# A change to a kernel

A Trainium2 kernel in Tile for eight cores. Each change is traced through the code before it is run; then its result is given, and at the end why.

## The inputs

From the reference program:

~~~python
kernel_name = 'mk_recurrent_d1_jaxref_r8_1856e0'
~~~

The reference program's inputs, by name, type and shape, before any split over the cores:

~~~text
L0_attn_x: bfloat16 [2, 1024, 512]
L0_attn_w_qkv: bfloat16 [1536, 512]
L0_attn_b_qkv: bfloat16 [1536]
L0_attn_w_out: bfloat16 [512, 512]
L0_attn_b_out: bfloat16 [512]
L0_ffn_w_gate: bfloat16 [8, 170, 64]
L0_ffn_w_up: bfloat16 [8, 170, 64]
L0_ffn_w_down: bfloat16 [8, 64, 170]
~~~

## The kernel

This version passes the check below.

~~~python
import numpy as np
import ml_dtypes
import concourse.bass as bass
import concourse.tile as tile
from concourse import mybir
from concourse.masks import make_identity
BF = mybir.dt.bfloat16
F32 = mybir.dt.float32
AF = mybir.ActivationFunctionType
ALU = mybir.AluOpType
AX = mybir.AxisListType
def input_shard_spec():
    return {"L0_attn_x": ("core_a", None, None)}
def _oct_struct():
    triples = [(1, 2, 3), (1, 4, 5), (1, 7, 6), (2, 4, 6), (2, 5, 7), (3, 4, 7), (3, 6, 5)]
    s = np.zeros((8, 8, 8), np.int64)
    s[0, 0, 0] = 1
    for i in range(1, 8):
        s[0, i, i] = 1
        s[i, 0, i] = 1
        s[i, i, 0] = -1
    for a, b, c in triples:
        for x, y, z in ((a, b, c), (b, c, a), (c, a, b)):
            s[x, y, z] = 1
            s[y, x, z] = -1
    return s
OCT = _oct_struct()
def _sign(i, k):
    return int(OCT[i ^ k, i, k])
def _tables():
    bf = ml_dtypes.bfloat16
    pos = np.arange(1024, dtype=np.float64)
    kal = np.zeros((4, 5, 4, 2, 1024), np.float32)
    qal = np.zeros((4, 5, 4, 2, 1024), np.float32)
    for r in range(4):
        for g in range(2):
            for j in range(4):
                v = (2.0 ** (-(8 * r + 2 * j + g + 1) / 4.0)) * pos
                a1 = v.astype(bf).astype(np.float64)
                a2 = (v - a1).astype(bf).astype(np.float64)
                a3 = (v - a1 - a2).astype(bf).astype(np.float64)
                kal[r, 0, j, g] = 1.0
                kal[r, 1, j, g] = a1
                kal[r, 2, j, g] = a2
                kal[r, 3, j, g] = a3
                kal[r, 4, j, g] = 1.0
                qal[r, 1:4, j, g] = 1.0
                qal[r, 4, j, g] = -v
    signs = np.zeros((128, 4), np.float32)
    for v, (s0, s1) in enumerate(((1, 1), (1, -1), (-1, 1), (-1, -1))):
        signs[:64, v] = s0
        signs[64:, v] = s1
    mk = np.zeros((128, 640), np.float32)
    for p in range(128):
        mk[p, 385 + p : 512] = -1e30
        mk[p, 512 : 512 + p] = -1e30
    return kal.astype(bf), qal.astype(bf), signs, mk.astype(bf)
VAR = {(1, 1): 0, (1, -1): 1, (-1, 1): 2, (-1, -1): 3}
def kernel(tc, ins, outs):
    nc = tc.nc
    x = ins["L0_attn_x"]
    wqkv = ins["L0_attn_w_qkv"]
    bqkv = ins["L0_attn_b_qkv"]
    wout = ins["L0_attn_w_out"]
    bout = ins["L0_attn_b_out"]
    wg, wu, wd = ins["L0_ffn_w_gate"], ins["L0_ffn_w_up"], ins["L0_ffn_w_down"]
    out = outs[0]
    kal_np, qal_np, signs_np, mk_np = _tables()
    t_kal = nc.inline_tensor(kal_np, name="t_kal")
    t_qal = nc.inline_tensor(qal_np, name="t_qal")
    t_signs = nc.inline_tensor(signs_np, name="t_signs")
    t_mk = nc.inline_tensor(mk_np, name="t_mk")
    groups = [list(range(8))]
    with (
        tc.sbuf_pool(name="const", bufs=1) as cp,
        tc.sbuf_pool(name="work", bufs=2) as wp,
        tc.sbuf_pool(name="pexp", bufs=12) as pp,
        tc.psum_pool(name="ps_s", bufs=5) as ps_s,
        tc.psum_pool(name="ps_o", bufs=1) as ps_o,
        tc.psum_pool(name="ps_m", bufs=2) as ps_m,
    ):
        pid = nc.sync.partition_id()
        r4 = pid % 4
        xt = cp.tile([128, 8, 512], BF, name="xt")
        xv = x[0].rearrange("(t p) d -> p t d", p=128)
        nc.sync.dma_start(out=xt[:, 0:2], in_=xv[:, 0:2])
        nc.scalar.dma_start(out=xt[:, 2:4], in_=xv[:, 2:4])
        nc.sync.dma_start(out=xt[:, 4:6], in_=xv[:, 4:6])
        nc.scalar.dma_start(out=xt[:, 6:8], in_=xv[:, 6:8])
        wq3 = cp.tile([128, 3, 512], BF, name="wq3")
        nc.sync.dma_start(
            out=wq3[:], in_=wqkv.rearrange("(k r) c -> r k c", k=3)[bass.ds(r4 * 128, 128)]
        )
        b3 = cp.tile([128, 3, 1], BF, name="b3")
        nc.sync.dma_start(
            out=b3[:], in_=bqkv.rearrange("(k r o) -> r k o", k=3, o=1)[bass.ds(r4 * 128, 128)]
        )
        mk = cp.tile([128, 640], BF, name="mk")
        nc.sync.dma_start(out=mk[:], in_=t_mk[:])
        ident = cp.tile([128, 128], BF, name="ident")
        eps = cp.tile([128, 1], F32, name="eps")
        nc.gpsimd.memset(eps[:], 1e-5)
        mhalf = cp.tile([128, 4], F32, name="mhalf")
        nc.gpsimd.memset(mhalf[:], -0.5)
        warm = cp.tile([128, 1], F32, name="warm")
        nc.scalar.activation(warm[:], eps[:], AF.Exp)
        make_identity(nc, ident[:])
        kaug = cp.tile([128, 2, 1024], BF, name="kaug")
        nc.gpsimd.memset(kaug[:].rearrange("p g q -> p (g q)").bitcast(F32), 0.0)
        qp = cp.tile([128, 2, 4, 1024], BF, name="qp")
        zeros = cp.tile([128, 512], BF, name="zeros")
        nc.vector.memset(zeros[:].bitcast(F32), 0.0)
        nc.vector.memset(qp[:, 0].rearrange("p j q -> p (j q)").bitcast(F32), 0.0)
        nc.gpsimd.memset(qp[:, 1].rearrange("p j q -> p (j q)").bitcast(F32), 0.0)
        wgu = cp.tile([85, 2, 2, 8, 64], BF, name="wgu")
        for m, w in enumerate((wg, wu)):
            for h in range(2):
                nc.sync.dma_start(out=wgu[:, m, h], in_=w.rearrange("j (h p) d -> h p j d", h=2)[h])
        wdn = cp.tile([128, 4, 170], BF, name="wdn")
        nc.sync.dma_start(out=wdn[:], in_=wd.rearrange("(t j) d o -> (j d) t o", j=2))
        nc.sync.dma_start(
            out=kaug[0:20], in_=t_kal[bass.ds(r4, 1)].rearrange("o r j g q -> (o r j) g q")
        )
        for j in range(4):
            nc.sync.dma_start(
                out=qp[j : 17 + j : 4, :, j],
                in_=t_qal[bass.ds(r4, 1)].rearrange("o r j g q -> (o r) j g q")[:, j],
            )
        signs = cp.tile([128, 4], F32, name="signs")
        nc.sync.dma_start(out=signs[:], in_=t_signs[:])
        ones_f = cp.tile([128, 128], F32, name="ones_f")
        nc.gpsimd.memset(ones_f[:], 1.0)
        ones_r = cp.tile([128, 128], BF, name="ones_r")
        nc.gpsimd.memset(ones_r[:], 0.0)
        nc.gpsimd.memset(ones_r[0:1, :], 1.0)
        mt = cp.tile([128, 8, 2, 128], BF, name="mt")
        nc.gpsimd.memset(mt[:].rearrange("p t g c -> p (t g c)").bitcast(F32), 0.0)
        vv = cp.tile([128, 8, 8, 18], BF, name="vv")
        nc.gpsimd.memset(vv[:, :, :, 16:18], 1.0)
        bias = cp.tile([128, 4], F32, name="bias")
        def st_tile(shape, dt):
            return ps_s.tile(shape, dt, name="st", tag="s")
        def s_tile(shape, dt):
            return ps_s.tile(shape, dt, name="s", tag="s")
        def m_tile(shape, dt):
            return ps_m.tile(shape, dt, name="m", tag="m")
        rr = [0]
        def h_tile(shape, dt):
            rr[0] ^= 1
            return (s_tile if rr[0] else st_tile)(shape, dt)
        mv = cp.tile([128, 8, 2], F32, name="mv")
        rstd = cp.tile([128, 8], F32, name="rstd")
        nmr = cp.tile([128, 8], F32, name="nmr")
        xn = cp.tile([128, 8, 512], BF, name="xn")
        xnT = cp.tile([128, 4, 1024], BF, name="xnT")
        xoT = cp.tile([128, 4, 4, 256], BF, name="xoT")
        def ln_stats(ts):
            for t in ts:
                st6 = wp.tile([128, 6], F32, name="st6", tag="st6", bufs=4)
                nc.vector.bn_stats(out=st6[:], in_=xt[:, t])
                nc.vector.bn_aggr(out=mv[:, t], in_=st6[:])
        def ln_rstd(a, b):
            ve = wp.tile([128, b - a], F32, name="ve", tag="ve")
            nc.vector.tensor_scalar(ve[:], mv[:, a:b, 1], 1e-5, None, op0=ALU.add)
            nc.gpsimd.tensor_tensor(rstd[:, a:b], ve[:], mhalf[:, 0 : b - a], op=ALU.pow)
        def ln_norm(a, b):
            nc.vector.scalar_tensor_tensor(
                out=nmr[:, a:b], in0=mv[:, a:b, 0], scalar=-1.0, in1=rstd[:, a:b], op0=ALU.mult, op1=ALU.mult
            )
            for t in range(a, b):
                nc.vector.tensor_scalar(
                    xn[:, t], xt[:, t], rstd[:, t : t + 1], nmr[:, t : t + 1], op0=ALU.mult, op1=ALU.add
                )
        busy = ps_o.tile([128, 512], F32, name="busy", tag="ops")
        def keep_warm(n):
            for _ in range(n):
                nc.tensor.matmul(busy[:], zeros[:, 0:128], zeros[:], start=True, stop=True)
        def xT(t):
            if t == 6:
                ps = ps_o.tile([128, 2, 4, 128], BF, name="busy2", tag="ops")
            else:
                ps = s_tile([128, 2, 4, 128], BF)
            for u in range(2):
                for c in range(4):
                    nc.tensor.transpose(ps[:, u, c], xn[:, t + u, 128 * c : 128 * c + 128], ident[:])
            return ps
        wqkT = cp.tile([128, 2, 4, 128], BF, name="wqkT")
        wvT = cp.tile([128, 4, 128], BF, name="wvT")
        def weight_turns():
            perm = ident[:].rearrange("p (j g d) -> p g d j", j=4, g=2)
            for kind in (0, 1):
                ps = h_tile([128, 4, 128], F32)
                for c in range(4):
                    nc.tensor.matmul(
                        ps[:, c].rearrange("p (g d j) -> p g d j", g=2, j=4), wq3[:, kind, 128 * c : 128 * c + 128], perm,
                        start=True, stop=True,
                    )
                nc.scalar.copy(wqkT[:, kind], ps[:])
            permc = cp.tile([128, 128], BF, name="permc")
            nc.gpsimd.tensor_copy(permc[:].rearrange("p (g d j) -> p g d j", g=2, j=4), perm)
            ps = h_tile([128, 2], F32)
            nc.tensor.matmul(ps[:], permc[:], b3[:, 0:2].rearrange("p k o -> p (k o)"), start=True, stop=True)
            nc.scalar.copy(bias[:, 0:2], ps[:])
            nc.scalar.mul(bias[:, 3:4], ps[:, 0:1], 0.25)
            nc.gpsimd.tensor_copy(bias[:, 2:3], b3[:, 2])
            ps = h_tile([128, 4, 128], BF)
            for c in range(4):
                nc.tensor.transpose(ps[:, c], wq3[:, 2, 128 * c : 128 * c + 128], ident[:])
            nc.scalar.copy(wvT[:], ps[:])
        qd = cp.tile([128, 2, 1024], BF, name="qd")
        def proj_k(hf):
            cs = slice(512 * hf, 512 * hf + 512)
            ps = h_tile([128, 512], F32)
            for c in range(4):
                nc.tensor.matmul(ps[:], wqkT[:, 1, c], xnT[:, c, cs], start=(c == 0), stop=(c == 3))
            for g in range(2):
                gs = slice(64 * g, 64 * g + 64)
                if g == 0 or hf == 1:
                    nc.scalar.activation(kaug[64:128, g, cs], ps[gs], AF.Identity, bias=bias[gs, 1:2])
                else:
                    nc.vector.tensor_scalar(kaug[64:128, g, cs], ps[gs], bias[gs, 1:2], None, op0=ALU.add)
        def proj_q(hf):
            cs = slice(512 * hf, 512 * hf + 512)
            ps = h_tile([128, 512], F32)
            for c in range(4):
                nc.tensor.matmul(ps[:], wqkT[:, 0, c], xnT[:, c, cs], start=(c == 0), stop=(c == 3))
            for g in range(2):
                gs = slice(64 * g, 64 * g + 64)
                if g == 0 or hf == 1:
                    nc.scalar.activation(qd[64:128, g, cs], ps[gs], AF.Identity, bias=bias[gs, 3:4], scale=0.25)
                else:
                    nc.vector.tensor_scalar(
                        qd[64:128, g, cs], ps[gs], bias[gs, 0:1], 0.25, op0=ALU.add, op1=ALU.mult
                    )
            for j in range(4):
                eng = (nc.sync, nc.gpsimd)[j % 2]
                eng.dma_start(out=qp[64 + j : 128 : 4, :, j, cs], in_=qd[64 + j : 128 : 4, :, cs])
        def proj_v(hf):
            ps = h_tile([128, 4, 128], F32)
            for u in range(4):
                t = 4 * hf + u
                for c in range(4):
                    nc.tensor.matmul(
                        ps[:, u], xnT[:, c, 128 * t : 128 * t + 128], wvT[:, c], start=(c == 0), stop=(c == 3)
                    )
            nc.scalar.copy(
                vv[:, 4 * hf : 4 * hf + 4, :, 0:16], ps[:].rearrange("p u (h d) -> p u h d", h=8)
            )
        def turn(t, eng):
            ps = xT(t)
            eng(xnT[:, :, 128 * t : 128 * t + 256].rearrange("p c (u q) -> p u c q", u=2), ps[:])
        def own_dma(hf):
            if hf == 0:
                nc.sync.dma_start(out=xoT[:, :, 0, 0:128], in_=xnT[:, :, bass.ds(r4 * 128, 128)])
                return
            for i in range(2):
                nc.sync.dma_start(
                    out=xoT[:, :, 0, 128 + 64 * i : 192 + 64 * i], in_=xnT[:, :, bass.ds(768 - 256 * i + r4 * 64, 64)]
                )
        sums = cp.tile([128, 3], F32, name="sums")
        nc.gpsimd.memset(sums[:], 0.0)
        junk = cp.tile([128, 1024], BF, name="junk")
        mean = cp.tile([128, 3], F32, name="mean")
        thr = cp.tile([128, 3], F32, name="thr")
        inv = cp.tile([128, 3], F32, name="inv")
        off = cp.tile([128, 1], F32, name="off")
        nc.gpsimd.memset(off[:], -192.0)
        shift = cp.tile([128, 1], F32, name="shift")
        nc.gpsimd.memset(shift[:], 192.0)
        prod = cp.tile([128, 2], F32, name="prod")
        zhalf = prod[:, 1:2]
        tgu = cp.tile([85, 2, 2, 512], BF, name="tgu")
        wgu_f = wgu[:].rearrange("p m h j d -> p m h (j d)")
        tdn = cp.tile([128, 4, 170], BF, name="tdn")
        tT = cp.tile([128, 4, 2, 2, 170], BF, name="tT")
        aD = cp.tile([85, 2, 4, 512], BF, name="aD")
        woT = cp.tile([128, 4, 512], BF, name="woT")
        def ternary(dst, src, m, np_):
            nc.vector.tensor_scalar(dst, src, inv[0:np_, m : m + 1], 192.0, op0=ALU.mult, op1=ALU.add)
            nc.vector.tensor_scalar(dst, dst, 193.0, 191.0, op0=ALU.min, op1=ALU.max)
        def absum(m):
            if m < 2:
                nc.scalar.activation(
                    junk[0:85], wgu[:, m].rearrange("p h j d -> p (h j d)"), AF.Abs, accum_out=sums[0:85, m : m + 1]
                )
                return
            nc.scalar.activation(
                junk[:, 0:680], wdn[:].rearrange("p t o -> p (t o)"), AF.Abs, accum_out=sums[:, 2:3]
            )
        def scales():
            ps = m_tile([128, 3], F32)
            nc.tensor.matmul(ps[:], ones_f[:], sums[:], start=True, stop=True)
            nc.vector.tensor_scalar(mean[:], ps[:], 1.0 / 87040.0, None, op0=ALU.mult)
            nc.vector.tensor_scalar(thr[:], mean[:], 0.5, None, op0=ALU.mult)
            nc.vector.reciprocal(inv[:], mean[:])
            nc.vector.tensor_mul(prod[:, 0:1], mean[:, 0:1], mean[:, 1:2])
            nc.vector.scalar_tensor_tensor(
                out=prod[:, 1:2], in0=prod[:, 0:1], scalar=0.25, in1=mean[:, 2:3], op0=ALU.mult, op1=ALU.mult
            )
        def variants(tt):
            ts = slice(128 * tt, 128 * tt + 128)
            for v in range(1, 4):
                nc.gpsimd.tensor_scalar(
                    xoT[:, :, v, ts], xoT[:, :, 0, ts], signs[:, v : v + 1], 1.0, op0=ALU.mult, op1=ALU.mult
                )
        def prep_gu(m):
            ps = m_tile([128, 4, 2, 86], BF)
            for jp in range(4):
                for h in range(2):
                    nc.tensor.transpose(
                        ps[:, jp, h, 0:85], tgu[:, m, h, 128 * jp : 128 * jp + 128], ident[0:85, 0:85]
                    )
            nc.scalar.activation(
                tT[:, :, 0, m].rearrange("p j (h o) -> p j h o", h=2), ps[:, :, :, 0:85], AF.Identity, bias=off[:]
            )
            nc.sync.dma_start(out=tT[0:64, :, 1, m], in_=tT[64:128, :, 0, m])
            nc.sync.dma_start(out=tT[64:128, :, 1, m], in_=tT[0:64, :, 0, m])
        def prep_wo(c2):
            ps = m_tile([128, 2, 4, 128], BF)
            for u in range(2):
                c = 2 * c2 + u
                for t in range(4):
                    nc.tensor.transpose(ps[:, u, t], wo[:, t, 128 * c : 128 * c + 128], ident[:])
            nc.scalar.copy(woT[:, 2 * c2 : 2 * c2 + 2], ps[:].rearrange("p u t c -> p u (t c)"))
        def prep_dn():
            ps = m_tile([85, 2, 4, 128], BF)
            for h in range(2):
                for t in range(4):
                    nc.tensor.transpose(ps[:, h, t], tdn[:, t, 85 * h : 85 * h + 85], ident[:])
            psf = ps[:].rearrange("p h t c -> p h (t c)")
            nc.vector.tensor_scalar(aD[:, :, 0], psf, -192.0, None, op0=ALU.add)
            nc.gpsimd.tensor_scalar(aD[:, :, 1], aD[:, :, 0], -1.0, 1.0, op0=ALU.mult, op1=ALU.mult)
            nc.gpsimd.tensor_copy(aD[:, :, 2:4], aD[:, :, 0:2])
        engs = {mybir.EngineType.PE, mybir.EngineType.Activation, mybir.EngineType.DVE}
        manual = tc.manual_schedule(engines=engs)
        manual.__enter__()
        tb4 = nc.tensor.partition_id() // 4 * 4
        ln_stats([0, 1, 2, 3])
        ln_rstd(0, 4)
        ln_stats([4])
        ln_norm(0, 4)
        ln_stats([5])
        keep_warm(14)
        weight_turns()
        turn(0, nc.scalar.copy)
        absum(0)
        absum(2)
        turn(2, nc.vector.tensor_copy)
        keep_warm(3)
        ln_stats([6, 7])
        ln_rstd(4, 8)
        wo = cp.tile([128, 4, 512], BF, name="wo")
        nc.sync.dma_start(out=wo[:], in_=wout.rearrange("(t p) c -> p t c", p=128))
        xo = cp.tile([128, 2, 512], BF, name="xo")
        nc.sync.dma_start(out=xo[:, 0], in_=x[0, bass.ds(r4 * 128, 128), :])
        for i in range(2):
            nc.sync.dma_start(out=xo[64 * i : 64 * i + 64, 1], in_=x[0, bass.ds(768 - 256 * i + r4 * 64, 64), :])
        bo = cp.tile([128, 512], BF, name="bo")
        nc.gpsimd.memset(bo[:].bitcast(F32), 0.0)
        nc.sync.dma_start(out=bo[0:1, :], in_=bout.rearrange("(o c) -> o c", o=1))
        proj_q(0)
        proj_k(0)
        own_dma(0)
        variants(0)
        proj_v(0)
        keep_warm(4)
        ln_norm(4, 8)
        absum(1)
        gout = cp.tile([128, 2, 512], F32, name="gout")
        hbs = [cp.tile([128, 8, 170], BF, name=f"hb{t}") for t in range(2)]
        hTs = [cp.tile([85, 16, 128], BF, name=f"hT{t}") for t in range(2)]
        def gate(tt, k):
            ps = m_tile([128, 2, 170], F32)
            for c in range(4):
                J = (2 * c) ^ k
                v = VAR[(_sign(2 * c, k), _sign(2 * c + 1, k))]
                nc.tensor.matmul(
                    ps[:], xoT[:, c, v, 128 * tt : 128 * tt + 128], tT[:, J // 2, J % 2],
                    start=(c == 0), stop=(c == 3),
                )
            th = wp.tile([128, 170], F32, name="th", tag="th", bufs=4)
            nc.scalar.activation(th[:], ps[:, 0], AF.Tanh, scale=thr[:, 0:1])
            if tt == 1 and k >= 7:
                pr = wp.tile([128, 170], F32, name="pr", tag="pr")
                nc.vector.scalar_tensor_tensor(
                    out=pr[:], in0=th[:], scalar=1.0, in1=ps[:, 0], op0=ALU.add, op1=ALU.mult
                )
                nc.vector.tensor_mul(hbs[tt][:, k], pr[:], ps[:, 1])
                return
            gu = wp.tile([128, 2, 170], F32, name="gu", tag="gu", bufs=4)
            nc.scalar.copy(gu[:], ps[:])
            pr = wp.tile([128, 170], F32, name="pr", tag="pr")
            nc.gpsimd.tensor_mul(pr[:], gu[:, 0], gu[:, 1])
            pt_ = wp.tile([128, 170], F32, name="pt_", tag="pt_")
            nc.gpsimd.tensor_mul(pt_[:], pr[:], th[:])
            nc.gpsimd.tensor_add(hbs[tt][:, k], pt_[:], pr[:])
        def hturn(tt, q):
            ps = m_tile([85, 8, 128], BF)
            for u in range(8):
                nc.tensor.transpose(
                    ps[:, u], hbs[tt][:].rearrange("p k (h o) -> p (k h) o", h=2)[:, 8 * q + u], ident[:]
                )
            (nc.vector.tensor_copy if tt else nc.scalar.copy)(hTs[tt][:, 8 * q : 8 * q + 8], ps[:])
        def down(tt, kk):
            ps = m_tile([128, 128], F32)
            n = 0
            for i in range(8):
                k0, k1 = 2 * kk, 2 * kk + 1
                j0, j1 = i ^ k0, i ^ k1
                b0 = j0 + (0 if _sign(i, k0) > 0 else 8)
                b1 = j1 + (0 if _sign(i, k1) > 0 else 8)
                while b1 < b0:
                    b1 += 16
                for h in range(2):
                    rhs = aD[:, h].rearrange("p s c -> p (s c)")
                    step = b1 - b0
                    rhs = rhs.rearrange("p (b d) -> p b d", d=64)[:, b0 : b1 + 1 : step]
                    nc.tensor.matmul(
                        ps[:].rearrange("p (a d) -> p a d", a=2), hTs[tt][:, 2 * i + h], rhs,
                        start=(n == 0), stop=(n == 15),
                    )
                    n += 1
            tz = wp.tile([128, 128], F32, name="tz", tag="tz")
            nc.scalar.activation(tz[:], ps[:], AF.Tanh, scale=zhalf)
            nc.vector.scalar_tensor_tensor(
                out=gout[:, tt, 128 * kk : 128 * kk + 128], in0=tz[:], scalar=1.0, in1=ps[:], op0=ALU.add, op1=ALU.mult
            )
        def tern_shift(m):
            nc.scalar.activation(tgu[:, m], wgu_f[:, m], AF.Identity, scale=inv[0:85, m : m + 1], bias=shift[0:85])
        def tern_clip(m):
            nc.vector.tensor_scalar(tgu[:, m], tgu[:, m], 193.0, 191.0, op0=ALU.min, op1=ALU.max)
        def tern_dn():
            ternary(tdn[:], wdn[:], 2, 128)
        def ffn_pieces():
            P = [(prep_gu, 0), (prep_gu, 1)] + [(gate, 0, k) for k in range(3)] + [(tern_dn,), (gate, 0, 3), (prep_dn,), (gate, 0, 4), (gate, 0, 5)]
            P += [(hturn, 0, 0), (gate, 0, 6), (prep_wo, 0), (gate, 0, 7), (prep_wo, 1), (hturn, 0, 1)]
            P += [(down, 0, k) for k in range(4)]
            P += [(gate, 1, k) for k in range(6)] + [(hturn, 1, 0), (gate, 1, 6), (gate, 1, 7), None, (hturn, 1, 1)]
            P += [(down, 1, k) for k in range(4)]
            return P
        XW = (128, 128, 64)
        osend = [cp.tile([128, 8, w], BF, name=f"osend{h}") for h, w in enumerate(XW)]
        orecv = [cp.tile([128, 8, w], BF, name=f"orecv{h}") for h, w in enumerate(XW)]
        nc.gpsimd.memset(osend[1][:, :, 0:64], 0.0)
        def s_banks(c):
            if c == 0:
                return [[(0, 0, 128, 0), (1, 0, 256, 128)]]
            if c == 1:
                return [[(0, 0, 384, 0)], [(1, 0, 512, 0)]]
            if c == 2:
                return [[(0, 0, 512, 0)], [(1, 0, 512, 0)], [(0, 512, 128, 0), (1, 512, 256, 128)]]
            return [[(0, 0, 512, 0)], [(1, 0, 512, 0)], [(0, 512, 384, 0)], [(1, 512, 512, 0)]]
        pms = {}
        def s_bank(c, g, segs, j):
            ps = s_tile([128, 512], F32)
            for i, (u, lo, n, off) in enumerate(segs):
                q0 = 128 * (2 * c + u)
                nc.tensor.matmul(
                    ps[:, off : off + n], qp[:, g, j, q0 : q0 + 128], kaug[:, g, lo : lo + n], start=(i == 0),
                    stop=True, skip_group_check=True,
                )
            for u, lo, n, off in segs:
                if c < 2:
                    if (c, g) not in pms:
                        pms[c, g] = wp.tile([128, 2, 4], F32, name="pm1", tag="pm1")
                    dst = pms[c, g][:, u, j : j + 1]
                else:
                    if (c, g) not in pms:
                        pms[c, g] = wp.tile([128, 2, 4, 2], F32, name="pm", tag="pm")
                    dst = pms[c, g][:, u, j, lo // 512 : lo // 512 + 1]
                if lo + n == 128 * (2 * c + u) + 128:
                    mj = wp.tile([128, 512], BF, name="mj", tag="mj")
                    nc.vector.tensor_tensor_reduce(
                        out=mj[:, 0:n], in0=ps[:, off : off + n], in1=mk[:, 512 - n : 512], scale=1.0, scalar=-3e38,
                        op0=ALU.add, op1=ALU.max, accum_out=dst,
                    )
                else:
                    nc.vector.tensor_reduce(out=dst, in_=ps[:, off : off + n], axis=AX.X, op=ALU.max)
        def max_combine(c, g):
            if c >= 2:
                nc.vector.tensor_reduce(
                    out=mt[:, 2 * c : 2 * c + 2, g, 0:4],
                    in_=pms[c, g][:], axis=AX.X, op=ALU.max, negate=True,
                )
            else:
                nc.vector.tensor_scalar(mt[:, 2 * c : 2 * c + 2, g, 0:4], pms[c, g][:], -1.0, None, op0=ALU.mult)
        def max_post(c, g, eng2=nc.sync):
            ps = m_tile([128, 2, 128], BF)
            for u in range(2):
                nc.tensor.transpose(ps[:, u], mt[:, 2 * c + u, g], ident[:])
            mr = wp.tile([4, 256], BF, name="mr", tag="mr")
            nc.vector.tensor_copy(mr[:], ps[0:4].rearrange("p u q -> p (u q)"))
            for j in range(4):
                eng = nc.sync if j % 2 == 0 else eng2
                eng.dma_start(out=qp[j : j + 1, g, j, 256 * c : 256 * c + 256], in_=mr[j : j + 1])
        def st_unit(c, g, j, kp):
            ps = st_tile([128, 512], F32)
            for kk in range(2):
                kb = 2 * kp + kk
                q0 = 256 * c + (128 if (kp == c and kk == 1) else 0)
                n = 256 * (c + 1) - q0
                nc.tensor.matmul(
                    ps[:, 256 * kk : 256 * kk + n], kaug[:, g, 128 * kb : 128 * kb + 128],
                    qp[:, g, j, q0 : q0 + n], start=(kk == 0), stop=(kp < c), skip_group_check=True,
                )
            return ps
        def st_exp(c, g, j, kp, ps):
            w = 512 if kp < c else 384
            if kp == c:
                for kk in range(2):
                    nc.tensor.matmul(
                        ps[:, 256 * kk : 256 * kk + 128], ident[:], mk[:, 512:640], start=False, stop=True,
                        skip_group_check=True,
                    )
            pt = pp.tile([128, 512], BF, name="pt", tag="pt")
            nc.scalar.activation(pt[:, 0:w], ps[:, 0:w], AF.Exp)
            return pt
        def pv(c, g, j, kp, pt, ops):
            for kk in range(2):
                kb = 2 * kp + kk
                for u in range(1 if (kp == c and kk == 1) else 0, 2):
                    col = 256 * kk + (0 if (kp == c and kk == 1) else 128 * u)
                    nc.tensor.matmul(
                        ops[:, u, 2 * j + g, 0:17], pt[:, col : col + 128], vv[:, kb, 2 * j + g, 0:17],
                        start=False, stop=False, skip_group_check=True,
                    )
        def norm_chunk(c, ops):
            rc = wp.tile([128, 2, 8, 1], F32, name="rc", tag="rc")
            nc.vector.reciprocal(rc[:], ops[:, :, :, 16:17])
            on = wp.tile([128, 2, 8, 16], BF, name="on", tag="on")
            nc.vector.tensor_mul(on[:], ops[:, :, :, 0:16], rc[:].to_broadcast([128, 2, 8, 16]))
            return on
        def send_chunk(c, on):
            ps = m_tile([128, 2, 128], BF)
            for u in range(2):
                nc.tensor.transpose(ps[:, u], on[:, u].rearrange("p h d -> p (h d)"), ident[:])
            src = ps[:].rearrange("p (o u) f -> p o (u f)", o=1).to_broadcast([128, 2, 256])
            if c < 2:
                dst = osend[0][:].rearrange("p (b s) f -> p b s f", b=2)[:, :, 2 * c : 2 * c + 2]
            else:
                dst = osend[c - 1][:, :, XW[c - 1] - 64 :].rearrange("p (b s) f -> p b s f", b=2)
                src = src.rearrange("p b (s f) -> p b s f", f=64)
            if c < 2:
                src = src.rearrange("p b (s f) -> p b s f", f=128)
            nc.vector.tensor_scalar(dst, src, bias[:, 2:3], None, op0=ALU.add)
        def exchange_half(h):
            with tc.collective(replica_groups=groups, shared_outs=[orecv[h][:]], sems=1) as cc:
                (recv,) = cc.sems
                inc = cc.remote_dma_broadcast_einops(
                    orecv[h][:], osend[h][:], remote_sem=recv, rearrange="R p S f -> S p R f"
                )
                cc.wait_inc(recv, inc, acquire=[orecv[h][:]])
        def finish_half(h, parts, engs):
            n = 512 // parts
            M = XW[h]
            w = 64 if h else 128
            tt = min(h, 1)
            rs = slice(M - w, M)
            first = (0, 512, 768)[h]
            yos = [cp.tile([128, n], BF, name=f"yown{h}{i}") for i in range(parts)]
            yas = [cp.tile([128, 8, n], BF, name=f"yall{h}{i}") for i in range(parts)]
            with tc.collective(replica_groups=groups, shared_outs=[t[rs] for t in yas], sems=parts) as cc:
                incs = []
                for i in range(parts):
                    cs = slice(n * i, n * i + n)
                    ps = m_tile([128, n], F32)
                    nc.tensor.matmul(ps[0:M], ones_r[:, 0:M], bo[:, cs], start=True, stop=False)
                    for R in range(4):
                        nc.tensor.matmul(
                            ps[0:M], orecv[h][:, bass.ds(tb4 + R, 1)].rearrange("p o f -> p (o f)"), woT[:, R, cs],
                            start=False, stop=(R == 3),
                        )
                    sg = wp.tile([128, n], F32, name="sg", tag="sg")
                    nc.vector.scalar_tensor_tensor(
                        out=sg[rs], in0=ps[rs], scalar=zhalf[rs], in1=gout[rs, tt, cs], op0=ALU.mult, op1=ALU.mult
                    )
                    nc.vector.tensor_add(yos[i][rs], sg[rs], xo[rs, tt, cs])
                    incs.append(
                        cc.remote_dma_broadcast_einops(
                            yas[i][rs], yos[i][rs], remote_sem=cc.sems[i], repeat="R p f -> S p R f"
                        )
                    )
                for i in range(parts):
                    cc.wait_inc(cc.sems[i], incs[i], acquire=[yas[i][rs]])
            if h == 1:
                late.append(lambda: store(h, parts, n, w, rs, first, yas, engs))
            else:
                store(h, parts, n, w, rs, first, yas, engs)
        late = []
        def store(h, parts, n, w, rs, first, yas, engs):
            for i in range(parts):
                cs = slice(n * i, n * i + n)
                for b in range(2):
                    engs[b].dma_start(
                        out=out[b, first : first + 4 * w, cs].rearrange("(r p) d -> p r d", p=w),
                        in_=yas[i][rs, 4 * b : 4 * b + 4],
                    )
        def fill_gen():
            for p in ffn_pieces():
                if p is not None:
                    p[0](*p[1:])
                yield
        order = (0, 1, 2, 3)
        steps = [(c, g) for c in order for g in range(2)]
        units = [(c, g, j, kp) for c, g in steps for kp in range(c + 1) for j in range(4)]
        sbanks = [(c, g, i, j) for c, g in steps for i in range(len(s_banks(c))) for j in range(4)]
        fill = fill_gen()
        opss = {}
        posts, sends, pend = [], [], []
        state = {"s": 0}
        now = [0]
        def do_s():
            if state["s"] == len(sbanks):
                return
            c, g, i, j = sbanks[state["s"]]
            state["s"] += 1
            s_bank(c, g, s_banks(c)[i], j)
            if i == len(s_banks(c)) - 1 and j == 3:
                max_combine(c, g)
                posts.append((now[0] + (1 if c < 2 else 2), c, g))
        def do_pv(c, g, j, kp, pt):
            if c not in opss:
                opss[c] = ps_o.tile([128, 2, 8, 17], F32, name="ops", tag="ops")
                nc.tensor.matmul(
                    opss[c][:].rearrange("p a b d -> p (a b d)"), zeros[:, 0:128], zeros[:, 0:272], start=True, stop=False,
                    skip_group_check=True,
                )
            pv(c, g, j, kp, pt, opss[c])
            if (g, j, kp) == (1, 3, c):
                sends.append((now[0] + 2, c, norm_chunk(c, opss[c])))
        def do_send():
            _, c, on = sends.pop(0)
            send_chunk(c, on)
            if c > 0:
                exchange_half(c - 1)
            if c == 3:
                nc.scalar.copy(warm[:], osend[2][:, 0, 0:1])
                late.pop()()
        turn(4, nc.scalar.copy)
        turn(6, nc.scalar.copy)
        scales()
        for _ in range(4):
            do_s()
        tern_shift(0)
        tern_shift(1)
        do_s()
        proj_q(1)
        max_post(*posts.pop(0)[1:], nc.gpsimd)
        for _ in range(3):
            do_s()
        proj_k(1)
        own_dma(1)
        variants(1)
        max_post(*posts.pop(0)[1:], nc.gpsimd)
        tern_clip(0)
        tern_clip(1)
        for _ in range(2):
            do_s()
        S_MARKS = ((0, 10), (9, 24), (18, 36), (31, 48), (42, 64), (58, 80))
        F_MARKS = ((0, 0), (1, 1), (3, 2), (6, 2), (22, 14), (50, 26), (74, 35))
        def ramp(marks, i):
            for (a, x), (b, y) in zip(marks, marks[1:]):
                if i <= b:
                    return x + -(-(y - x) * (i - a) // (b - a))
            return marks[-1][1]
        NF = len(ffn_pieces())
        filled = 0
        LAG = 2
        hold = 0
        for i, (c, g, j, kp) in enumerate(units):
            now[0] = i
            pt = st_exp(c, g, j, kp, st_unit(c, g, j, kp))
            pend.append((c, g, j, kp, pt))
            want_s = ramp(S_MARKS, i + 1)
            want_f = ramp(F_MARKS, i + 1)
            if i == 3:
                proj_v(1)
            while True:
                more = False
                if state["s"] < min(want_s, len(sbanks)):
                    do_s()
                    more = True
                if filled < min(want_f, NF):
                    next(fill, None)
                    filled += 1
                    more = True
                if not more:
                    break
            n = 0
            while len(pend) > LAG and n < 2 and i >= hold:
                last = pend[0][1:] == (1, 3, pend[0][0])
                do_pv(*pend.pop(0))
                n += 1
                if last:
                    hold = i + 4
            while posts and posts[0][0] <= i:
                max_post(*posts.pop(0)[1:])
            while sends and sends[0][0] <= i:
                do_send()
            if i == 44:
                finish_half(0, 1, (nc.gpsimd, nc.gpsimd))
            if i == 74:
                finish_half(1, 1, (nc.scalar, nc.scalar))
        while pend:
            do_pv(*pend.pop(0))
        while sends:
            do_send()
        finish_half(2, 2, (nc.sync, nc.sync))
        manual.__exit__(None, None, None)
~~~

## The check

Each version is built for the chip and then run in the instruction-level simulator with its race detector on. The run must end, and the outputs must be finite and agree with the reference within bounds. A version can fail by a data race, a semaphore race, a deadlock, NaN or inf, wrong values, a read of memory that it has not written, or a refusal by the build. The simulator fills memory that was never written with NaN and refuses most reads of bytes that still belong to an earlier tile. Tile gives a tile its slot at its first write; tiles of one tag take their slots in the order in which the code first writes them, while other ready work may be reordered; a deadlock over slots is found when the kernel is built.

## Change 1, to the kernel above

~~~diff
--- before.py
+++ after.py
@@ -271,9 +271,11 @@
         zhalf = prod[:, 1:2]
         tgu = cp.tile([85, 2, 2, 512], BF, name="tgu")
         wgu_f = wgu[:].rearrange("p m h j d -> p m h (j d)")
-        tdn = cp.tile([128, 4, 170], BF, name="tdn")
+        tdn = cp.tile([128, 4, 192], BF, name="tdn")
+        nc.gpsimd.memset(tdn[:, :, 170:192], 192.0)
         tT = cp.tile([128, 4, 2, 2, 170], BF, name="tT")
-        aD = cp.tile([85, 2, 4, 512], BF, name="aD")
+        aM = cp.tile([128, 4, 512], BF, name="aM")
+        aR = cp.tile([128, 4, 512], BF, name="aR")
         woT = cp.tile([128, 4, 512], BF, name="woT")
         def ternary(dst, src, m, np_):
             nc.vector.tensor_scalar(dst, src, inv[0:np_, m : m + 1], 192.0, op0=ALU.mult, op1=ALU.add)
@@ -323,14 +325,25 @@
                     nc.tensor.transpose(ps[:, u, t], wo[:, t, 128 * c : 128 * c + 128], ident[:])
             nc.scalar.copy(woT[:, 2 * c2 : 2 * c2 + 2], ps[:].rearrange("p u t c -> p u (t c)"))
         def prep_dn():
-            ps = m_tile([85, 2, 4, 128], BF)
-            for h in range(2):
-                for t in range(4):
-                    nc.tensor.transpose(ps[:, h, t], tdn[:, t, 85 * h : 85 * h + 85], ident[:])
-            psf = ps[:].rearrange("p h t c -> p h (t c)")
-            nc.vector.tensor_scalar(aD[:, :, 0], psf, -192.0, None, op0=ALU.add)
-            nc.gpsimd.tensor_scalar(aD[:, :, 1], aD[:, :, 0], -1.0, 1.0, op0=ALU.mult, op1=ALU.mult)
-            nc.gpsimd.tensor_copy(aD[:, :, 2:4], aD[:, :, 0:2])
+            ps = m_tile([128, 4, 128], BF)
+            pr = m_tile([128, 4, 2, 64], F32)
+            for t in range(4):
+                nc.tensor.transpose(ps[:, t], tdn[:, t, 0:128], ident[:])
+            for t in range(4):
+                for b in range(2):
+                    for u in range(2):
+                        jj = b ^ u
+                        nc.tensor.matmul(
+                            pr[64 * b : 64 * b + 64, t, u], tdn[:, t, 128:192], ident[:, 64 * jj : 64 * jj + 64],
+                            start=True, stop=True, skip_group_check=True,
+                        )
+            psf = ps[:].rearrange("p t c -> p (t c)")
+            nc.vector.tensor_scalar(aM[:, 0], psf, -192.0, None, op0=ALU.add)
+            nc.scalar.activation(aR[:, 0], pr[:].rearrange("p t u d -> p (t u d)"), AF.Identity, bias=off[:])
+            nc.gpsimd.tensor_scalar(aM[:, 1], aM[:, 0], -1.0, 1.0, op0=ALU.mult, op1=ALU.mult)
+            nc.gpsimd.tensor_copy(aM[:, 2:4], aM[:, 0:2])
+            for v in range(1, 4):
+                nc.gpsimd.tensor_scalar(aR[:, v], aR[:, 0], signs[:, v : v + 1], 1.0, op0=ALU.mult, op1=ALU.mult)
         engs = {mybir.EngineType.PE, mybir.EngineType.Activation, mybir.EngineType.DVE}
         manual = tc.manual_schedule(engines=engs)
         manual.__enter__()
@@ -367,8 +380,10 @@
         ln_norm(4, 8)
         absum(1)
         gout = cp.tile([128, 2, 512], F32, name="gout")
-        hbs = [cp.tile([128, 8, 170], BF, name=f"hb{t}") for t in range(2)]
-        hTs = [cp.tile([85, 16, 128], BF, name=f"hT{t}") for t in range(2)]
+        hbs = [cp.tile([128, 8, 192], BF, name=f"hb{t}") for t in range(2)]
+        hTs = [cp.tile([128, 12, 128], BF, name=f"hT{t}") for t in range(2)]
+        for t in range(2):
+            nc.gpsimd.memset(hbs[t][:, :, 170:192], 0.0)
         def gate(tt, k):
             ps = m_tile([128, 2, 170], F32)
             for c in range(4):
@@ -385,7 +400,7 @@
                 nc.vector.scalar_tensor_tensor(
                     out=pr[:], in0=th[:], scalar=1.0, in1=ps[:, 0], op0=ALU.add, op1=ALU.mult
                 )
-                nc.vector.tensor_mul(hbs[tt][:, k], pr[:], ps[:, 1])
+                nc.vector.tensor_mul(hbs[tt][:, k, 0:170], pr[:], ps[:, 1])
                 return
             gu = wp.tile([128, 2, 170], F32, name="gu", tag="gu", bufs=4)
             nc.scalar.copy(gu[:], ps[:])
@@ -393,33 +408,39 @@
             nc.gpsimd.tensor_mul(pr[:], gu[:, 0], gu[:, 1])
             pt_ = wp.tile([128, 170], F32, name="pt_", tag="pt_")
             nc.gpsimd.tensor_mul(pt_[:], pr[:], th[:])
-            nc.gpsimd.tensor_add(hbs[tt][:, k], pt_[:], pr[:])
+            nc.gpsimd.tensor_add(hbs[tt][:, k, 0:170], pt_[:], pr[:])
         def hturn(tt, q):
-            ps = m_tile([85, 8, 128], BF)
-            for u in range(8):
-                nc.tensor.transpose(
-                    ps[:, u], hbs[tt][:].rearrange("p k (h o) -> p (k h) o", h=2)[:, 8 * q + u], ident[:]
-                )
-            (nc.vector.tensor_copy if tt else nc.scalar.copy)(hTs[tt][:, 8 * q : 8 * q + 8], ps[:])
+            ps = m_tile([128, 6, 128], BF)
+            for u in range(6):
+                n = 6 * q + u
+                src = hbs[tt][:, n, 0:128] if n < 8 else hbs[tt][:, 2 * n - 16 : 2 * n - 14, 128:192]
+                nc.tensor.transpose(ps[:, u], src, ident[:])
+            (nc.vector.tensor_copy if tt else nc.scalar.copy)(hTs[tt][:, 6 * q : 6 * q + 6], ps[:])
         def down(tt, kk):
             ps = m_tile([128, 128], F32)
-            n = 0
-            for i in range(8):
-                k0, k1 = 2 * kk, 2 * kk + 1
-                j0, j1 = i ^ k0, i ^ k1
-                b0 = j0 + (0 if _sign(i, k0) > 0 else 8)
-                b1 = j1 + (0 if _sign(i, k1) > 0 else 8)
-                while b1 < b0:
+            out2 = ps[:].rearrange("p (a d) -> p a d", a=2)
+            mm = []
+            for n in range(12):
+                blocks = []
+                for k in (2 * kk, 2 * kk + 1):
+                    if n < 8:
+                        blocks.append((n ^ k) + (0 if _sign(n, k) > 0 else 8))
+                    else:
+                        i = 2 * (n - 8)
+                        blocks.append((i ^ k) + 8 * VAR[(_sign(i, k), _sign(i + 1, k))])
+                src = (aM if n < 8 else aR)[:].rearrange("p s (j d) -> p (s j) d", d=64)
+                b0, b1 = blocks
+                if n < 8 and b1 < b0:
                     b1 += 16
-                for h in range(2):
-                    rhs = aD[:, h].rearrange("p s c -> p (s c)")
-                    step = b1 - b0
-                    rhs = rhs.rearrange("p (b d) -> p b d", d=64)[:, b0 : b1 + 1 : step]
-                    nc.tensor.matmul(
-                        ps[:].rearrange("p (a d) -> p a d", a=2), hTs[tt][:, 2 * i + h], rhs,
-                        start=(n == 0), stop=(n == 15),
-                    )
-                    n += 1
+                if b1 > b0:
+                    mm.append((out2, n, src[:, b0 : b1 + 1 : b1 - b0]))
+                else:
+                    mm.append((out2[:, 0], n, src[:, b0]))
+                    mm.append((out2[:, 1], n, src[:, b1]))
+            for x, (dst, n, rhs) in enumerate(mm):
+                nc.tensor.matmul(
+                    dst, hTs[tt][:, n], rhs, start=(x == 0), stop=(x == len(mm) - 1), skip_group_check=True
+                )
             tz = wp.tile([128, 128], F32, name="tz", tag="tz")
             nc.scalar.activation(tz[:], ps[:], AF.Tanh, scale=zhalf)
             nc.vector.scalar_tensor_tensor(
@@ -430,7 +451,7 @@
         def tern_clip(m):
             nc.vector.tensor_scalar(tgu[:, m], tgu[:, m], 193.0, 191.0, op0=ALU.min, op1=ALU.max)
         def tern_dn():
-            ternary(tdn[:], wdn[:], 2, 128)
+            ternary(tdn[:, :, 0:170], wdn[:], 2, 128)
         def ffn_pieces():
             P = [(prep_gu, 0), (prep_gu, 1)] + [(gate, 0, k) for k in range(3)] + [(tern_dn,), (gate, 0, 3), (prep_dn,), (gate, 0, 4), (gate, 0, 5)]
             P += [(hturn, 0, 0), (gate, 0, 6), (prep_wo, 0), (gate, 0, 7), (prep_wo, 1), (hturn, 0, 1)]
@@ -656,7 +677,7 @@
         tern_clip(1)
         for _ in range(2):
             do_s()
-        S_MARKS = ((0, 10), (9, 24), (18, 36), (31, 48), (42, 64), (58, 80))
+        S_MARKS = ((0, 10), (9, 24), (18, 36), (31, 48), (41, 64), (56, 80))
         F_MARKS = ((0, 0), (1, 1), (3, 2), (6, 2), (22, 14), (50, 26), (74, 35))
         def ramp(marks, i):
             for (a, x), (b, y) in zip(marks, marks[1:]):
@@ -692,7 +713,7 @@
                 do_pv(*pend.pop(0))
                 n += 1
                 if last:
-                    hold = i + 4
+                    hold = i + 5
             while posts and posts[0][0] <= i:
                 max_post(*posts.pop(0)[1:])
             while sends and sends[0][0] <= i:
~~~

### Trace

1. The diff, hunk by hunk.
 - Constants: `tdn` grows to [128,4,192] with a gpsimd memset of 170:192 to 192.0. `aD` is replaced by `aM` and `aR`, [128,4,512] each.
 - `prep_dn`: two tiles of tag "m" (bf16 `ps`, fp32 `pr`), four transposes, sixteen 64-column matmuls, one DVE and one ACT evacuation, five gpsimd ops.
 - `hbs` becomes [128,8,192] with zeroed pads, and `hTs` becomes [128,12,128].
 - `gate`: writes are narrowed to `0:170`.
 - `hturn`: six transposes per call. `down`: twelve stationary tiles, some matmuls split.
 - `tern_dn`: the destination is sliced. `S_MARKS`: the last two marks come earlier. `hold`: i + 4 becomes i + 5.

2. Constants. Does SBUF grow? Bytes per partition: `tdn` +176; `aD` was 2·4·512·2 = 8192 and `aM`+`aR` are 4096+4096 = 8192; each `hb` +352; each `hT` falls from 4096 to 3072. The net is 176 + 704 − 2048 = −1168, so space shrinks.

3. Who writes `tdn` before `prep_dn` reads it? `ternary(tdn[:, :, 0:170], wdn[:], 2, 128)` writes columns 0..169 and the memset writes 170..191. `(tern_dn,)` is piece 6 and `(prep_dn,)` is piece 8. Every byte of 0:128 and 128:192 has a writer that comes earlier in the code, and Tile orders the reads after it.

4. `prep_dn`, PSUM. `ps` takes 4·128·2 = 1024 bytes and `pr` takes 4·2·64·4 = 2048, one bank exactly. Can both "m" slots being taken at once deadlock? `ps` is first written by the transposes and `pr` by the matmuls after them. Each earlier "m" tile (`scales`, `prep_gu`, `gate`, `max_post`, `send_chunk`) has its last reader inside its own function, earlier in program order on ACT or DVE. The next tile, in `gate(0,4)` or a `max_post`, waits for one of the two readers (`ps` on DVE, `pr` on ACT), and the following one for the other. Both readers depend only on earlier work: PE work and, for the `pr` reader, also the memset of `off`. No cycle results.

5. The sixteen matmuls. `pr[64 * b : 64 * b + 64, t, u]` starts at partition 0 or 64, with M = 64 and K = 128. The Trainium skill's TensorE page lists output starts of 0/32/64/96 as the column-tile positions, so 64 is legal. Does `start=True` on every matmul destroy earlier columns? The skill's PSUM page says `first_mm` clears bits, not data, over the bank and the written quadrants. Each 64×64 block is written once and never accumulated, so the data stays. Both halves contract over all 128 rows, so no two row tiles meet in the bank; only column tiles differ, which that page allows.

6. Values of `aR`. out[o,d] = sum over p of tdn[p,t,128+o]·ident[p,64jj+d] = tdn[64jj+d,t,128+o], with jj = b^u. Column block c = 2t+u therefore holds weight block c^b in half b. For t=1, u=0, b=1, jj=1 gives block 3 = 2^1. The values 191, 192 and 193 fit eight significant bits, so bf16 holds them; minus 192 they are −1, 0, 1, and the pad rows o = 42..63 give 0. `aR[:, v]` multiplies by `signs`, s0 on partitions below 64 and s1 above. `off` is a [128,1] constant set to −192. GpSimd touches only SBUF here; ACT and DVE read PSUM and write SBUF.

7. `aM`: plane 0 is +, plane 1 is −, and planes 2 and 3 repeat them. The two copied planes are ordered after both sources by Tile. `ps` is [128,4,128], so column block 2t+j carries weight block 2t+j for hidden 0..127.

8. `hbs` pads: the memset covers `170:192` for all 8 k, and the gates fill 0:170. The order of `hturn` has changed: are its inputs complete? `hturn(0,0)` reads n = 0..5, that is k = 0..5, and follows `(gate, 0, 5)`. `hturn(0,1)` reads k = 6, 7 and the pairs (0,1),(2,3),(4,5),(6,7), after `gate(0,7)`. For tt = 1, gates 0..5 come before the first turn and 6, 7 before the second. The first turn now waits for gates 4 and 5 on gpsimd; those products depend only on ACT work issued earlier, the copy into `gu` and the Tanh into `th`, so this costs time, not progress.

9. `hturn` operand: `hbs[tt][:, 2 * n - 16 : 2 * n - 14, 128:192]` is [128,2,64] with strides 192 and 1, a three-dimensional stationary operand. Is it legal? It has 128 columns in all, partitions come from dim 0, and both later steps stay inside the row. The SBUF page gives operands up to 4-D patterns. Elsewhere the code passes 2-D data to `transpose`; whether the builder compares shapes strictly cannot be read from the printed lines. This stays a small build risk. The output order is (k, o), so partition 64b+o of `hT[n]` holds k = 2n−16+b, matching `aR`. `ps` is 6·128·2 = 1536 bytes, inside one bank.

10. `down`, first trip, kk=0, n=0: k = 0, 1. b0 is 0 plus 0 for a positive sign; b1 is 1, plus 8 if negative. b1 > b0, so the first matmul covers all of `out2` with `start=True` and sets all 128 columns' bits. For every n < 8 the blocks differ modulo 8, and `b1 += 16` lifts b1 above b0, at most 31, inside the 32 blocks. One correction of 16 suffices because b0 ≤ 15.

11. `down`, n = 8..11. i = 2(n−8) is even, so block i^k in half b holds (i^k)^b = (i+b)^k, as needed, with plane VAR of the two signs. Largest index: 7 + 24 = 31. When b1 < b0, two 64-column matmuls run without start and add onto bits already set. If n=11 is split, only the second half carries `stop`; the PSUM page says `last_mm` has no observable effect on hardware, and `skip_group_check=True` is given. The 24 stream tiles collapse to the same sum of 8·170 products.

12. `S_MARKS`. Units: chunk 3 has g=0 at 48..63 and g=1 at 64..79. The 64th S bank now falls at i = 40 with post at 42, and the 80th at i = 55 with post at 57. Both precede units 48 and 64, so row j of `qp` is set before `st_unit` reads it. Each S tile is consumed inside `s_bank`; the `pm` tiles close in order with two slots. Earlier is safe.

13. `hold`: could delaying `pv` by one exceed 12 `pt` slots? With the hold active `pend` would reach 7. In fact `pend[0][1:]` is (g, j, kp, pt), four elements, compared with three in `(1, 3, pend[0][0])`, so `last` is always False and the edited line never runs. Step 13's 7 is thus unreached, and sends keep their old times.

14. Forecast. No hunk touches a collective, remote DMA or semaphore. The riskiest new access is the pad region read by the paired transposes, closed by `nc.gpsimd.memset(hbs[t][:, :, 170:192], 0.0)`; next is the partial accumulation in `down`, closed by the full-width n=0 start. The remaining doubt is the builder's view of the three-dimensional transpose input and the partition-64 output. The version is expected to pass.

Verdict before the run: it passes the check (chance of passing: 84 in 100).

### Result

The version was refused by the build.

~~~text
AssertionError: matmul: the stationary operand (lhsT) lowers to [[1536, 128], [192, 2], [1, 64]], which must be a [K, M] pattern with exactly one free dimension (got 3 dims including the partition dim); slice or rearrange lhsT so its free dims merge (the compiler back end: "RHS AP can only have one free dimension")
~~~

## Trying a fix

The message says a stationary operand lowers to [[1536, 128], [192, 2], [1, 64]], two free dimensions where one is allowed. 1536 is 8·192, the row of `hbs`; 192 is the step between k planes. In `hturn`, n >= 8 passes `hbs[tt][:, 2 * n - 16 : 2 * n - 14, 128:192]`, which the change introduced: two runs of 64, 192 apart. Step 9 saw these strides but judged the pattern legal. A repair can put the two tails next to each other, so that they form one run of 128. Separate tail tiles `hrs`, [128, 8, 64], do this, with each gate's product stored as columns 0:128 and 128:170, and keep six transposes per turn. The other new stationary operands, `tdn[:, t, 0:128]`, `tdn[:, t, 128:192]`, `hbs[tt][:, n, 0:128]` and `hTs[tt][:, n]`, have one free dimension already.

~~~diff
--- before.py
+++ after.py
@@ -381,8 +381,9 @@
         absum(1)
         gout = cp.tile([128, 2, 512], F32, name="gout")
-        hbs = [cp.tile([128, 8, 192], BF, name=f"hb{t}") for t in range(2)]
+        hbs = [cp.tile([128, 8, 128], BF, name=f"hb{t}") for t in range(2)]
+        hrs = [cp.tile([128, 8, 64], BF, name=f"hr{t}") for t in range(2)]
         hTs = [cp.tile([128, 12, 128], BF, name=f"hT{t}") for t in range(2)]
         for t in range(2):
-            nc.gpsimd.memset(hbs[t][:, :, 170:192], 0.0)
+            nc.gpsimd.memset(hrs[t][:, :, 42:64], 0.0)
         def gate(tt, k):
             ps = m_tile([128, 2, 170], F32)
@@ -401,5 +402,6 @@
                     out=pr[:], in0=th[:], scalar=1.0, in1=ps[:, 0], op0=ALU.add, op1=ALU.mult
                 )
-                nc.vector.tensor_mul(hbs[tt][:, k, 0:170], pr[:], ps[:, 1])
+                nc.vector.tensor_mul(hbs[tt][:, k], pr[:, 0:128], ps[:, 1, 0:128])
+                nc.vector.tensor_mul(hrs[tt][:, k, 0:42], pr[:, 128:170], ps[:, 1, 128:170])
                 return
             gu = wp.tile([128, 2, 170], F32, name="gu", tag="gu", bufs=4)
@@ -409,10 +411,14 @@
             pt_ = wp.tile([128, 170], F32, name="pt_", tag="pt_")
             nc.gpsimd.tensor_mul(pt_[:], pr[:], th[:])
-            nc.gpsimd.tensor_add(hbs[tt][:, k, 0:170], pt_[:], pr[:])
+            nc.gpsimd.tensor_add(hbs[tt][:, k], pt_[:, 0:128], pr[:, 0:128])
+            nc.gpsimd.tensor_add(hrs[tt][:, k, 0:42], pt_[:, 128:170], pr[:, 128:170])
         def hturn(tt, q):
             ps = m_tile([128, 6, 128], BF)
             for u in range(6):
                 n = 6 * q + u
-                src = hbs[tt][:, n, 0:128] if n < 8 else hbs[tt][:, 2 * n - 16 : 2 * n - 14, 128:192]
+                if n < 8:
+                    src = hbs[tt][:, n]
+                else:
+                    src = hrs[tt][:, 2 * n - 16 : 2 * n - 14].rearrange("p k d -> p (k d)")
                 nc.tensor.transpose(ps[:, u], src, ident[:])
             (nc.vector.tensor_copy if tt else nc.scalar.copy)(hTs[tt][:, 6 * q : 6 * q + 6], ps[:])
~~~

The tail pair now has strides 64 and 1 and merges to one run of 128, so each stationary operand has one free dimension. Columns 0:42 come from the gates and 42:64 from the memset, leaving no byte unwritten. SBUF stays equal: 128 plus 64 columns replace 192. Partition 64b+o still holds k = 2n−16+b, as `aR` expects. What remains is a second fault hidden by the refusal, chiefly the `pr` output at partition 64 or the split accumulation in `down`. Chance of passing: 85 in 100.

The patched version passed the check.

The run confirms that the merged tail operand builds, and it shows no second fault: the `pr` output at partition 64 and the split accumulation in `down` pass too. The patch cures the fault for the check; the patched version was not run on a chip. Each gate now stores its product in two writes instead of one. The paired tails and the twelve stationary tiles stay. The `S_MARKS` hunk was not tested alone.

## Why change 1 failed

Outside the DoubleRow modes, a stationary operand must lower to a [K, M] pattern: the partition dimension and exactly one free dimension. The rule comes from the build's message. Two free dimensions of more than one element each merge into one where the outer step equals the inner step times the inner count; here the inner step is 1 and the inner count 64, but the outer step was 192. The earlier kernel's `(k h) o` view took one run of 85 elements by an index, so its operand kept to the rule.

On a chip. The build refuses this version, so no program exists and nothing reaches a chip.

The trace in hindsight. Step 9 reached the deciding line and passed it. It wrote down the pattern "[128,2,64] with strides 192 and 1", then relied on "The SBUF page gives operands up to 4-D patterns". That is the general layout of an operand; it was assumed, unchecked, to hold for a stationary one. The "small build risk" that it left was framed as a shape comparison, not as a dimension limit. The printed code gave a warning: every stationary operand in the passing kernel has one free dimension, while several moving operands and outputs have more (`perm`, `rhs`, the rearranged `ps` outputs).

Step 10, on which the block steps in `down` rest, holds. Step 11's "24 stream tiles" is a wrong count: `down` formerly ran 16 matmuls per call over 16 stationary tiles and now uses 12. Its "8·170 products" is right. The patched version keeps the lines of steps 4 to 7 and 12 and replaces the pad and gate writes of step 8.

To carry over. When a transpose or matmul gets a new stationary slice, write its steps and counts and check that the free dims merge into one; a pair of rows cut to part of their width does not merge.
